# Attention pipeline: second layer norm (x1, bn2, rstd2, xn2) moved one step later and interleaved with the probability splits, with the xn2 transposes reordered on PE and ACT

A Trainium2 kernel in raw Bass, reviewed for correctness before it was run.

## The reference

~~~python
import numpy as np
import jax
import jax.numpy as jnp
def _softmax(x, axis=-1):
    return jax.nn.softmax(x, axis=axis)
def _gelu(x):
    return jax.nn.gelu(x, approximate=True)
def _silu(x):
    return jax.nn.silu(x)
def _sigmoid(x):
    return jax.nn.sigmoid(x)
def _layernorm(x, axis=-1, eps=1e-05):
    m = jnp.mean(x, axis=axis, keepdims=True)
    v = jnp.var(x, axis=axis, keepdims=True)
    return (x - m) / jnp.sqrt(v + eps)
def _scatter_add(tgt, idx, src, axis=0):
    return tgt.at[idx].add(src)
def _segment_sum(src, seg, n):
    return jax.ops.segment_sum(src, seg, n)
kernel_name = 'mk_xattn_ffn_d1_seqx_r4_6b61cf'
def setup_inputs(seed: int=0):
    np.random.seed(seed)
    _w = jnp.asarray
    def _rec_inputs():
        import jax
        import jax.numpy as jnp
        _rk = jax.random.key(seed)
        x = -0.0003929 + 0.9999 * jax.random.normal(jax.random.fold_in(_rk, 1), (16, 512, 256), jnp.float32)
        _lenS = 512 - jax.random.randint(jax.random.fold_in(_rk, 7), (16,), 0, max(1, 512 // 4) + 1, jnp.int32)
        _lenS2 = 1601 - jax.random.randint(jax.random.fold_in(_rk, 8), (16,), 0, max(1, 1601 // 4) + 1, jnp.int32)
        _ctx_1024P = jax.random.normal(jax.random.fold_in(_rk, 11), (16, 16, 256), jnp.float32)
        _ctx_1024c = jax.random.dirichlet(jax.random.fold_in(_rk, 511), 0.3 * jnp.ones((16,), jnp.float32), (16, 1601))
        _ctx_1024t = jnp.einsum('bsk,bkd->bsd', _ctx_1024c, _ctx_1024P)
        _ctx_1024t = _ctx_1024t * jax.lax.rsqrt(jnp.mean(jnp.square(_ctx_1024t)) + 1e-12) * 0.953939
        ctx_1024 = 2.81802e-05 + 1.00001 * (_ctx_1024t + 0.3 * jax.random.normal(jax.random.fold_in(_rk, 611), (16, 1601, 256), jnp.float32))
        _validS = jnp.arange(512)[None, :] < _lenS[:, None]
        _validS2 = jnp.arange(1601)[None, :] < _lenS2[:, None]
        _causal = jnp.tril(jnp.ones((512, 512), dtype=bool))
        mask_BxSxS2_ik1 = jnp.where(jnp.broadcast_to(_validS2[:, None, :], (16, 512, 1601)), 1, 0).astype(jnp.int32)
        return (x, ctx_1024, mask_BxSxS2_ik1)
    x, ctx_1024, mask_BxSxS2_ik1 = _rec_inputs()
    def _L0_xattn_setup():
        import jax, jax.numpy as jnp
        import numpy as np
        B, L, H = (8, 512, 256)
        SCALE = float(np.sqrt(H))
        EPS = 1e-05
        key = jax.random.key(seed)
        ks = jax.random.split(key, 12)
        s = 1.0 / np.sqrt(H)
        return {'queries': jax.random.normal(ks[0], (B, L, H), jnp.float32), 'keys': jax.random.normal(ks[1], (B, L, H), jnp.float32), 'values': jax.random.normal(ks[2], (B, L, H), jnp.float32), 'mask': jax.random.randint(ks[3], (B, L, L), 0, 2, jnp.int32), 'Wq': jax.random.normal(ks[4], (H, H), jnp.float32) * s, 'bq': jnp.zeros((H,), jnp.float32), 'Wk': jax.random.normal(ks[5], (H, H), jnp.float32) * s, 'bk': jnp.zeros((H,), jnp.float32), 'Wv': jax.random.normal(ks[6], (H, H), jnp.float32) * s, 'bv': jnp.zeros((H,), jnp.float32), 'ln_gamma': jnp.ones((H,), jnp.float32), 'ln_beta': jnp.zeros((H,), jnp.float32)}
    _L0_xattn_all = _L0_xattn_setup()
    _L0_xattn_in = {k: v for k, v in _L0_xattn_all.items() if k in ('Wq', 'bq', 'Wk', 'bk', 'Wv', 'bv', 'ln_gamma', 'ln_beta')}
    del _L0_xattn_all
    def _L0_ffn_setup():
        import jax, jax.numpy as jnp
        import numpy as np
        key = jax.random.key(seed)
        ks = jax.random.split(key, 5)
        B, Sq, M, E, H = (4, 512, 256, 8, 1024)
        x = jax.random.normal(ks[0], (B, Sq, M), dtype=jnp.float32)
        wg = jax.random.normal(ks[1], (M, E), dtype=jnp.float32) * (1.0 / np.sqrt(M))
        w1 = jax.random.normal(ks[2], (E, M, H), dtype=jnp.float32) * (1.0 / np.sqrt(M))
        b1 = jnp.zeros((E, H), dtype=jnp.float32)
        w2 = jax.random.normal(ks[3], (E, H, M), dtype=jnp.float32) * (1.0 / np.sqrt(H))
        b2 = jnp.zeros((E, M), dtype=jnp.float32)
        return {'x': x, 'wg': wg, 'w1': w1, 'b1': b1, 'w2': w2, 'b2': b2}
    _L0_ffn_all = _L0_ffn_setup()
    _L0_ffn_in = {k: v for k, v in _L0_ffn_all.items() if k in ('wg', 'w1', 'b1', 'w2', 'b2')}
    del _L0_ffn_all
    return {'x': x, 'ctx_1024': ctx_1024, 'mask_BxSxS2_ik1': mask_BxSxS2_ik1, 'L0_xattn_Wq': _L0_xattn_in['Wq'], 'L0_xattn_bq': _L0_xattn_in['bq'], 'L0_xattn_Wk': _L0_xattn_in['Wk'], 'L0_xattn_bk': _L0_xattn_in['bk'], 'L0_xattn_Wv': _L0_xattn_in['Wv'], 'L0_xattn_bv': _L0_xattn_in['bv'], 'L0_xattn_ln_gamma': _L0_xattn_in['ln_gamma'], 'L0_xattn_ln_beta': _L0_xattn_in['ln_beta'], 'L0_ffn_wg': _L0_ffn_in['wg'], 'L0_ffn_w1': _L0_ffn_in['w1'], 'L0_ffn_b1': _L0_ffn_in['b1'], 'L0_ffn_w2': _L0_ffn_in['w2'], 'L0_ffn_b2': _L0_ffn_in['b2']}
def reference(x, ctx_1024, mask_BxSxS2_ik1, L0_xattn_Wq, L0_xattn_bq, L0_xattn_Wk, L0_xattn_bk, L0_xattn_Wv, L0_xattn_bv, L0_xattn_ln_gamma, L0_xattn_ln_beta, L0_ffn_wg, L0_ffn_w1, L0_ffn_b1, L0_ffn_w2, L0_ffn_b2):
    import jax
    import jax.numpy as jnp
    def _L0_xattn_ref(queries, keys, values, mask, Wq, bq, Wk, bk, Wv, bv, ln_gamma, ln_beta):
        import jax, jax.numpy as jnp
        import numpy as np
        B, L, H = (8, 512, 256)
        SCALE = float(np.sqrt(H))
        EPS = 1e-05
        Q = queries @ Wq + bq
        K = keys @ Wk + bk
        V = values @ Wv + bv
        scores = jnp.einsum('bik,bjk->bij', Q, K) / SCALE
        scores = jnp.where(mask == 0, -jnp.inf, scores)
        probs = jax.nn.softmax(scores, axis=-1)
        context = jnp.einsum('bij,bjk->bik', probs, V)
        mu = jnp.mean(context, axis=-1, keepdims=True)
        var = jnp.var(context, axis=-1, keepdims=True)
        normed = (context - mu) * jax.lax.rsqrt(var + EPS)
        return normed * ln_gamma + ln_beta
    def _L0_ffn_ref(x, wg, w1, b1, w2, b2):
        import jax, jax.numpy as jnp
        import numpy as np
        B, Sq, M = x.shape
        E = wg.shape[1]
        S = B * Sq
        C = S // E
        xt = x.reshape(S, M)
        gates = jax.nn.softmax(xt @ wg, axis=-1)
        expert_idx = jnp.argmax(gates, axis=-1)
        mask1 = jax.nn.one_hot(expert_idx, E, dtype=xt.dtype)
        locations = jnp.cumsum(mask1, axis=0) - 1.0
        pos = jnp.sum(locations * mask1, axis=1).astype(jnp.int32)
        keep = (pos < C).astype(xt.dtype)
        gate_val = jnp.sum(gates * mask1, axis=1) * keep
        slot = expert_idx.astype(jnp.int32) * C + jnp.clip(pos, 0, C - 1)
        disp = jnp.zeros((E * C, M), dtype=xt.dtype).at[slot].add(xt * keep[:, None])
        disp = disp.reshape(E, C, M)
        h = jax.nn.relu(jnp.einsum('ecm,emh->ech', disp, w1) + b1[:, None, :])
        eo = jnp.einsum('ech,ehm->ecm', h, w2) + b2[:, None, :]
        out = eo.reshape(E * C, M)[slot] * gate_val[:, None]
        return out.reshape(B, Sq, M)
    x = x + _L0_xattn_ref(_layernorm(x, axis=-1), ctx_1024, ctx_1024, mask_BxSxS2_ik1, L0_xattn_Wq, L0_xattn_bq, L0_xattn_Wk, L0_xattn_bk, L0_xattn_Wv, L0_xattn_bv, L0_xattn_ln_gamma, L0_xattn_ln_beta)
    x = x + _L0_ffn_ref(_layernorm(x, axis=-1), L0_ffn_wg, L0_ffn_w1, L0_ffn_b1, L0_ffn_w2, L0_ffn_b2)
    return x
_drawn_inputs = setup_inputs
def setup_inputs(seed=0):
    import zlib
    import numpy as np
    out = dict(_drawn_inputs(seed))
    spreads = {'L0_xattn_bq': (0.0, 0.1),
     'L0_xattn_bk': (0.0, 0.8),
     'L0_xattn_bv': (0.0, 0.1),
     'L0_xattn_ln_gamma': (1.0, 0.2),
     'L0_xattn_ln_beta': (0.0, 0.1),
     'L0_ffn_b1': (0.0, 0.481),
     'L0_ffn_b2': (0.0, 0.341)}
    factors = {}
    for name, (base, spread) in spreads.items():
        noise = np.random.default_rng([zlib.crc32(name.encode()), seed]).standard_normal(out[name].shape)
        drawn = base * np.exp(spread * noise) if base else spread * noise
        out[name] = jnp.asarray(drawn.astype(out[name].dtype))
    for name, factor in factors.items():
        out[name] = (out[name] * factor).astype(out[name].dtype)
    return out
~~~

## The kernel before

This version passed the check below.

Parts that the change does not touch are left out, as marked.

~~~python
from contextlib import ExitStack
import concourse.bass as bass
from concourse import mybir
ALU = mybir.AluOpType
ACT = mybir.ActivationFunctionType
AX = mybir.AxisListType
F32 = mybir.dt.float32
F32R = mybir.dt.float32r
BF16 = mybir.dt.bfloat16
I32 = mybir.dt.int32
U32 = mybir.dt.uint32
P = 128
NB, SQ, D = 16, 512, 256
SK = 1601
KT = D // P
QT = SQ // P
NT = NB * QT
JF = SK // P
JR = SK - JF * P
JT = JF + 1
PIECES = [(0, 4), (4, 7), (7, 10), (10, JT)]
CH = 512
NC = (SK + CH - 1) // CH
CW = 2 * ((SK + 2 * NC - 1) // (2 * NC))
SKP = NC * CW
EXPERTS, HID = 8, 1024
TOKENS = NB * SQ
CAP = TOKENS // EXPERTS
ROW = D + 4
SCALE = 1.0 / float(D) ** 0.5
EPS = 1e-5
MASKED = -1e30
NOWHERE = 65536.0
FIRST_STEP, LAST_STEP = -QT, NT + QT
# ... lines 35 to 47 left out
class At:
# ... lines 49 to 58 left out
    def count(self, f):
        v = self.value(f)
        assert not isinstance(v, int) or v > 0, "a wait for nothing"
        return v
    def ahead(self, eng, *fs):
        counts = [self.count(f) for f in fs]
        for n, v in enumerate(counts):
# ... lines 66 to 69 left out
ATTENTION = Pipeline("attention", FIRST_STEP, 2 * QT, 2 * QT, NB // 2 - 2, LAST_STEP)
def tile_ok(t):
    return 0 <= t < NT
def batch_ok(b):
    return 0 <= b < NB
def turn_groups(t):
    out = []
    if tile_ok(t - 1):
        out += [("probs", t - 1, c) for c in range(NC)]
    if tile_ok(t - 3):
        out.append(("xn2", t - 3, 0))
    if tile_ok(t - 2):
        out.append(("attn", t - 2, 0))
    b, r = t // QT + 1, t % QT
    if batch_ok(b):
        out += [("ctx", b, 2 * r), ("ctx", b, 2 * r + 1)]
        if r == 1:
            out += [("xn", b, 0), ("xn", b, 1)]
        if r == 2:
            out += [("qk", b, 0), ("qk", b, 1)]
    return out
def small_groups(t):
    out = []
    if tile_ok(t - 2):
        out.append(("value", t - 2))
# ... lines 95 to 102 left out
SETUP_TURNS = [("setup", 0, n) for n in range(3)]
SPLIT_KINDS = ("probs", "ctx", "qk")
TURNS = SETUP_TURNS + [g for t in range(FIRST_STEP, LAST_STEP + 1) for g in turn_groups(t)]
TURN_NO = {g: n for n, g in enumerate(TURNS)}
SPLITS = {g: n for n, g in enumerate(g for g in TURNS if g[0] in SPLIT_KINDS)}
SETUP_SMALL = [("setup", 0)]
READ_BY_ACT = ("logits",)
SMALLS = SETUP_SMALL + [g for t in range(FIRST_STEP, LAST_STEP + 1) for g in small_groups(t)]
SMALL_NO = {g: n for n, g in enumerate(SMALLS)}
SMALL_READ = {g: n for n, g in enumerate(g for g in SMALLS if g[0] not in READ_BY_ACT)}
# ... lines 113 to 118 left out
def attention(nc, dram, keep):
    with ExitStack() as ctx:
        def sb(name, shape, dt=F32):
            return ctx.enter_context(nc.sbuf_tensor(name, shape, dt))
        def sem(name):
            return ctx.enter_context(nc.semaphore(name))
# ... lines 125 to 201 left out
        scores = ctx.enter_context(nc.psum_tensor("scores", [P, NC, CH], F32))
        turn = [ctx.enter_context(nc.psum_tensor(f"turn{n}", [P, CH], F32)) for n in range(2)]
        outp = ctx.enter_context(nc.psum_tensor("outp", [P, CH], F32))
        small = ctx.enter_context(nc.psum_tensor("small", [P, CH], F32))
        S = {}
# ... lines 207 to 217 left out
        MET = (S["consts"], 14)
# ... lines 219 to 236 left out
        def _(sp):
# ... lines 238 to 254 left out
            def step(at):
# ... lines 256 to 262 left out
                if tile_ok(t + 1):
                    if tile_ok(t):
                        count, = at.ahead(sp, lambda t: t + 1)
                        sp.wait_ge(*MET)
                        sp.wait_ge(S["mask_ready"], count)
                    sp.dma_start(mask_in[:], mask_v[at.value(lambda t: t + 1)]).then_inc(S["mask_in"], 16)
                if tile_ok(t):
                    if tile_ok(t - 4):
                        count, = at.ahead(sp, lambda t: t - 3)
                        sp.wait_ge(*MET)
                        sp.wait_ge(S["x1_done"], count)
                    sp.dma_start(xres[t % 4][:], x_t[at.value(lambda t: t)]).then_inc(xres_in[t % 4], 16)
                if t == -1:
                    sp.wait_ge(S["blank_set"], 3)
# ... lines 277 to 280 left out
                if 0 < nb < NB:
                    turn_full, ctx_hi_done, ctx_lo_done = at.ahead(sp, nth(TURN_NO, ("ctx", nb - 1, 2 * q + 1), t, QT),
                        lambda t: t + QT - 1,
                        lambda t: t + QT - 1)
                    sp.wait_ge(*MET)
                    sp.wait_ge(S["turn_full"], turn_full)
                    sp.wait_ge(S["ctx_hi_done"], ctx_hi_done)
                    sp.wait_ge(S["ctx_lo_done"], ctx_lo_done)
                    load_piece(at.value(lambda t: (t - 2) // QT + 2), q)
                if 0 < b + 2 < NB and r == 3:
                    count, = at.ahead(sp, nth(TURN_NO, ("xn", b + 1, 1), t, QT))
                    sp.wait_ge(*MET)
                    sp.wait_ge(S["turn_full"], count)
                    sp.dma_start(xb[:], x_v[at.value(lambda t: t // QT + 2)]).then_inc(S["x_in"], 16)
            ATTENTION.run(sp, step)
            for n in range(2):
                sp.wait_ge(store_done[n], 16 * NT // 2)
                sp.wait_ge(scatter_done[n], 16 * NT // 2)
        @block.gpsimd
        def _(pool):
            g = nc.gpsimd
            g.memset(ident[:], 0.0).then_inc(S["consts"], 1)
            g.memset(tri[:], 0.0).then_inc(S["consts"], 1)
            g.memset(ones[:], 1.0).then_inc(S["consts"], 1)
            g.memset(halves[:], -0.5).then_inc(S["consts"], 1)
            for n in range(2):
                g.memset(mask_add[n][:, SK:SKP], MASKED).then_inc(S["consts"], 1)
# ... lines 308 to 311 left out
            g.iota(token[:], pattern=[[P, QT]], base=0, channel_multiplier=1,
                   allow_small_or_imprecise_dtypes=True).then_inc(S["consts"], 1)
            pool.wait_ge(S["consts"], 12)
            g.affine_select(out=ident[:], in_=ident[:], compare_op=ALU.not_equal, fill=1.0, base=0,
                            pattern=[[-1, P]], channel_multiplier=1).then_inc(S["consts"], 1)
# ... lines 317 to 320 left out
            g.memset(countb[:], 0.0).then_inc(S["blank_set"], 1)
            pool.wait_ge(S["bcast_in"], 48)
            def low_part(at, b, r):
                j0, j1 = PIECES[r]
                full = min(j1, JF)
                par = b % 2
                pool.wait_ge(S["ctx_hi_done"], at.count(lambda t: t + QT + 1))
                last = g.tensor_tensor(out=ctx_lo[par][:, j0:full, :], in0=ctx_in[:, j0:full, :],
                                       in1=ctx_hi[par][:, j0:full, :].bitcast(F32), op=ALU.subtract)
                if j1 == JT:
                    last = g.tensor_tensor(out=ctx_lo[par][0:JR, JF, :], in0=ctx_in[0:JR, JF, :],
                                           in1=ctx_hi[par][0:JR, JF, :].bitcast(F32), op=ALU.subtract)
                last.then_inc(S["ctx_lo_done"], 1)
            def step(at):
                t, b, r = at.t, at.batch, at.quarter
                if tile_ok(t - 2):
                    pool.wait_ge(S["var1"], at.count(lambda t: t - 1))
                    g.tensor_tensor(out=rstd1[:], in0=ve1[:], in1=halves[:, 0:1], op=ALU.pow).then_inc(S["rstd1"], 1)
                if batch_ok(b + 1) and r == 0:
                    pool.wait_ge(S["varx"], at.count(lambda t: t // QT + 2))
                    g.tensor_tensor(out=rstdx[:], in0=vex[:], in1=halves[:], op=ALU.pow).then_inc(S["rstdx"], 1)
                if tile_ok(t - 2):
                    pool.wait_ge(S["var2"], at.count(lambda t: t - 1))
                    k = (t - 2) // QT % 2
                    g.tensor_tensor(out=row[k][:, (t - 2) % QT, D + 1:D + 2], in0=ve2[:], in1=halves[:, 0:1],
                                    op=ALU.pow).then_inc(S["rstd2"], 1)
                if batch_ok(b - 2) and r == 0:
                    k = b % 2
                    slot_ready, gate_done, token_set = at.ahead(pool, lambda t: t // QT - 1,
                        lambda t: t // QT - 1,
                        lambda t: t // QT - 1)
                    pool.wait_ge(*MET)
                    pool.wait_ge(S["slot_ready"], slot_ready)
                    pool.wait_ge(S["gate_done"], gate_done)
                    pool.wait_ge(S["token_set"], token_set)
                    if b == 2:
                        pool.wait_ge(S["blanks_out"], 16)
                    for i in range(QT):
                        g.indirect_dma_start(
                            out=slots, out_offset=bass.IndirectOffsetOnAxis(ap=slot[k][:, i:i + 1], axis=0),
                            in_=row[k][:, i, :], in_offset=None, bounds_check=TOKENS - 1, oob_is_err=False) \
                            .then_inc(scatter_done[k], 16)
                if batch_ok(b + 1):
                    low_part(at, b + 1, r)
                if tile_ok(t - 1):
                    pool.wait_ge(xres_in[(t - 1) % 4], at.count(lambda t: 16 * ((t - 1) // 4 + 1)))
                    g.tensor_tensor(out=xres[(t - 1) % 4][:], in0=xres[(t - 1) % 4][:], in1=beta_all[:],
                                    op=ALU.add).then_inc(S["xres_beta"], 1)
            ATTENTION.run(pool, step)
        @block.scalar
        def _(act):
            a = nc.scalar
            def evac(at, group, t0, per, out, in_, **kw):
                act.wait_ge(S["turn_full"], at.count(nth(TURN_NO, group, t0, per)))
                a.activation(out, in_, kw.pop("func", ACT.Copy), **kw).then_inc(S["turn_evac"], 1)
            def ctx_high(at, i):
# ... lines 377 to 380 left out
            for n, dst in enumerate((wq_t, wk_t, mqk)):
                act.wait_ge(S["turn_full"], n + 1)
                a.activation(dst[:].rearrange("p k n -> p (k n)"), turn[n % 2][:], ACT.Copy).then_inc(S["turn_evac"], 1)
            def step(at):
                t, b, r = at.t, at.batch, at.quarter
                if tile_ok(t - 1):
                    for c in range(NC):
                        g = ("probs", t - 1, c)
                        bank = turn[TURN_NO[g] % 2]
                        if c < NC - 1:
                            dst, src = probsT_hi[:, 4 * c:4 * c + 4, :].rearrange("p j q -> p (j q)"), bank[:]
                        else:
                            dst, src = probsT_hi[0:JR, JF, :], bank[0:JR, 0:P]
                        evac(at, g, t, 1, dst, src)
                if tile_ok(t - 3):
                    g = ("xn2", t - 3, 0)
                    evac(at, g, t, 1, xn2T[:].rearrange("p k q -> p (k q)"), turn[TURN_NO[g] % 2][:, 0:KT * P])
                if tile_ok(t - 2):
                    g = ("attn", t - 2, 0)
                    evac(at, g, t, 1, attnT[:].rearrange("p k q -> p (k q)"), turn[TURN_NO[g] % 2][:, 0:KT * P])
                if tile_ok(t):
                    act.wait_ge(S["max_neg"], at.count(lambda t: t + 1))
                    a.activation(probs[:], probs[:], ACT.Exp, bias=negmax[:, t % 2:t % 2 + 1], scale=SCALE,
                                 accum_out=rowsum[:, t % 2:t % 2 + 1]).then_inc(S["exp_done"], 1)
                if batch_ok(b + 1):
                    par = (b + 1) % 2
                    ctx_high(at, 2 * r)
                    piece_in(at, act)
                    j0, j1 = PIECES[r]
                    full = min(j1, JF)
                    last = a.activation(ctx_hi[par][:, j0:full, :], ctx_in[:, j0:full, :], ACT.Copy)
                    if j1 == JT:
                        last = a.activation(ctx_hi[par][0:JR, JF, :], ctx_in[0:JR, JF, :], ACT.Copy)
                    last.then_inc(S["ctx_hi_done"], 1)
                    ctx_high(at, 2 * r + 1)
                if tile_ok(t - 1):
                    act.wait_ge(S["sum_inv"], at.count(lambda t: t))
                    act.wait_ge(S["out_full"], at.count(lambda t: t))
                    a.activation(attn[:], outp[:, 0:D], ACT.Copy, scale=rsum[:, (t - 1) % 2:(t - 1) % 2 + 1]) \
                        .then_inc(S["attn_ready"], 1)
                if tile_ok(t - 3):
                    act.wait_ge(S["small_full"], at.count(nth(SMALL_NO, ("logits", t - 3), t)))
                    if (t - 3) % QT == 0 and t - 3 > 0:
                        act.wait_ge(S["below_set"], at.count(lambda t: (t - 3) // QT))
# ... lines 425 to 442 left out
        def _(dve):
            v = nc.vector
            TT, TS, STT = v.tensor_tensor, v.tensor_scalar, v.scalar_tensor_tensor
# ... lines 446 to 456 left out
            dve.wait_ge(S["small_read"], 1)
            dve.wait_ge(S["bcast_in"], 48)
            def low(at, group, t0, per, out, psum, hi, bias=None):
                dve.wait_ge(S["turn_evac"], at.count(nth(TURN_NO, group, t0, per)))
                if bias is None:
                    ins = TT(out=out, in0=psum, in1=hi.bitcast(F32), op=ALU.subtract)
                else:
                    ins = STT(out=out, in0=psum, scalar=bias, in1=hi.bitcast(F32), op0=ALU.add, op1=ALU.subtract)
                ins.then_inc(S["turn_low"], 1)
            def mask_prep(at):
                dve.wait_ge(S["mask_in"], at.count(lambda t: 16 * (t + 2)))
                TS(mask_add[(at.t + 1) % 2][:, 0:SK], mask_in[:], 0.0, MASKED, ALU.is_equal, ALU.mult) \
                    .then_inc(S["mask_ready"], 1)
            def ctx_low(at, i):
                par = (at.batch + 1) % 2
                g = ("ctx", at.batch + 1, i)
                keys = piece_keys(i // 2)
                low(at, g, at.t, QT, ctxT_lo[par][:, i % 2, keys], turn[TURN_NO[g] % 2][:, 0:keys.stop - keys.start],
                    ctxT_hi[par][:, i % 2, keys])
            def norm_tail(at):
                t = at.t
                k, i = (t - 2) // QT % 2, (t - 2) % QT
                dve.wait_ge(S["rstd1"], at.count(lambda t: t - 1))
                dve.wait_ge(S["xres_beta"], at.count(lambda t: t - 1))
                dve.wait_ge(S["scaled_set"], at.count(lambda t: t - 1))
                if i == 0 and (t - 2) // QT >= 2:
                    dve.wait_ge(store_done[k], at.count(lambda t: 16 * QT * ((t - 2) // QT // 2)))
                    dve.wait_ge(scatter_done[k], at.count(lambda t: 16 * QT * ((t - 2) // QT // 2)))
                x1 = row[k][:, i, 0:D]
                STT(out=x1, in0=scaled[:], scalar=rstd1[:], in1=xres[(t - 2) % 4][:],
                    op0=ALU.mult, op1=ALU.add).then_inc(S["x1_done"], 1)
                dve.wait_ge(S["x1_done"], at.count(lambda t: t - 1))
                v.bn_stats(bn2[:], x1).then_inc(S["bn2_set"], 1)
                count, = at.ahead(dve, lambda t: t - 1)
                dve.wait_ge(*MET)
                dve.wait_ge(S["bn2_set"], count)
                v.bn_aggr(mv2[:], bn2[:]).then_inc(S["mv2_set"], 1)
                dve.wait_ge(S["mv2_set"], at.count(lambda t: t - 1))
                v.tensor_copy(row[k][:, i, D:D + 1], mv2[:, 0:1])
                v.tensor_scalar_add(ve2[:], mv2[:, 1:2], EPS).then_inc(S["var2"], 1)
            def step(at):
                t, b, r = at.t, at.batch, at.quarter
                if tile_ok(t - 1):
                    dve.wait_ge(S["exp_done"], at.count(lambda t: t))
                    v.reciprocal(rsum[:, (t - 1) % 2:(t - 1) % 2 + 1], rowsum[:, (t - 1) % 2:(t - 1) % 2 + 1]) \
                        .then_inc(S["sum_inv"], 1)
                    for c in range(NC):
                        g = ("probs", t - 1, c)
                        bank = turn[TURN_NO[g] % 2]
                        if c < NC - 1:
                            sl = lambda a: a[:, 4 * c:4 * c + 4, :].rearrange("p j q -> p (j q)")
                            low(at, g, t, 1, sl(probsT_lo), bank[:], sl(probsT_hi))
                        else:
                            low(at, g, t, 1, probsT_lo[0:JR, JF, :], bank[0:JR, 0:P], probsT_hi[0:JR, JF, :])
                if tile_ok(t):
                    o = t % 2
                    scores_full, mask_ready = at.ahead(dve, lambda t: t + 1,
                        lambda t: t + 1)
                    dve.wait_ge(*MET)
                    dve.wait_ge(S["scores_full"], scores_full)
                    dve.wait_ge(S["mask_ready"], mask_ready)
                    v.tensor_tensor_reduce(out=probs[:].rearrange("p (c w) -> p c w", c=NC), in0=scores[:, :, 0:CW],
                                           in1=mask_add[o][:].rearrange("p (c w) -> p c w", c=NC), scale=1.0,
                                           scalar=-3e38, op0=ALU.add, op1=ALU.max,
                                           accum_out=rowmax[:, o:o + 1]).then_inc(S["max_raw"], 1)
                    kb = kb16[b % 2][:, r:r + 1]
                    dve.wait_ge(S["max_raw"], at.count(lambda t: t + 1))
                    STT(out=fullmax[:, o:o + 1], in0=rowmax[:, o:o + 1], scalar=SCALE, in1=kb,
                        op0=ALU.mult, op1=ALU.add).then_inc(S["max_full"], 1)
                    dve.wait_ge(S["max_full"], at.count(lambda t: t + 1))
                    TT(out=negmax[:, o:o + 1], in0=kb, in1=fullmax[:, o:o + 1], op=ALU.subtract) \
                        .then_inc(S["max_neg"], 1)
                if tile_ok(t + 1):
                    mask_prep(at)
                if batch_ok(b + 1):
                    ctx_low(at, 2 * r)
                if tile_ok(t - 2):
                    dve.wait_ge(S["small_full"], at.count(nth(SMALL_NO, ("value", t - 2), t)))
                    TT(out=value[:], in0=small[:, D:2 * D], in1=bv_all[:], op=ALU.add).then_inc(S["small_read"], 1)
                    dve.wait_ge(S["small_read"], at.count(nth(SMALL_READ, ("value", t - 2), t)))
                    v.bn_stats(bn1[:], value[:]).then_inc(S["bn1_set"], 1)
                    count, = at.ahead(dve, lambda t: t - 1)
                    dve.wait_ge(*MET)
                    dve.wait_ge(S["bn1_set"], count)
                    v.bn_aggr(mv1[:], bn1[:]).then_inc(S["mv1_set"], 1)
                    dve.wait_ge(S["mv1_set"], at.count(lambda t: t - 1))
                    v.tensor_scalar_add(ve1[:], mv1[:, 1:2], EPS).then_inc(S["var1"], 1)
                    STT(out=scaled[:], in0=value[:], scalar=mv1[:, 0:1], in1=gamma_all[:],
                        op0=ALU.subtract, op1=ALU.mult).then_inc(S["scaled_set"], 1)
                if batch_ok(b + 1):
                    ctx_low(at, 2 * r + 1)
                    par = (b + 1) % 2
                    if r == 0:
# ... lines 550 to 553 left out
                        count, = at.ahead(dve, lambda t: t // QT + 2)
                        dve.wait_ge(*MET)
                        dve.wait_ge(S["bnx_set"], count)
                        for i in range(QT):
                            last = v.bn_aggr(mvx[:, i, :], bnx[:, i, :])
                        last.then_inc(S["mvx_set"], 1)
                        dve.wait_ge(S["mvx_set"], at.count(lambda t: t // QT + 2))
                        v.tensor_scalar_add(vex[:], mvx[:, :, 1], EPS).then_inc(S["varx"], 1)
                    if r == 1:
                        dve.wait_ge(S["rstdx"], at.count(lambda t: t // QT + 2))
                        for i in range(QT):
                            last = TS(xb[:, i, :], xb[:, i, :], mvx[:, i, 0:1], rstdx[:, i:i + 1],
                                      ALU.subtract, ALU.mult)
                        last.then_inc(S["xnorm_done"], 1)
                if tile_ok(t - 2):
                    norm_tail(at)
                if batch_ok(b + 1):
                    if r == 2:
                        for m in range(KT):
                            g = ("qk", b + 1, m)
                            low(at, g, t, QT, qkT_lo[par][:, m, :], turn[TURN_NO[g] % 2][:], qkT_hi[par][:, m, :],
                                bias=qbias[:, m:m + 1])
                        dve.wait_ge(S["small_full"], at.count(nth(SMALL_NO, ("keybias", b + 1), t, QT)))
                        TS(kb16[par][:], small[:, 16:16 + QT], bqk[:], SCALE, ALU.add, ALU.mult) \
                            .then_inc(S["small_read"], 1)
                if tile_ok(t - 2):
                    k, i = (t - 2) // QT % 2, (t - 2) % QT
                    dve.wait_ge(S["rstd2"], at.count(lambda t: t - 1))
                    TS(xn2[:], row[k][:, i, 0:D], mv2[:, 0:1], row[k][:, i, D + 1:D + 2], ALU.subtract, ALU.mult) \
                        .then_inc(S["xn2_done"], 1)
                if batch_ok(b - 1) and r == 2:
                    router(at)
                if batch_ok(b - 1) and r == 3:
                    places(at)
            nbatch = lambda t: t // QT
            def router(at):
                k = (at.batch - 1) % 2
                wide = lambda a: a.unsqueeze(2).broadcast_to([P, QT, EXPERTS])
                dve.wait_ge(S["logits_read"], at.count(lambda t: t - 2))
                v.tensor_reduce(best[:], logits[:], AX.X, ALU.max).then_inc(S["best_set"], 1)
                dve.wait_ge(S["best_set"], at.count(nbatch))
                TT(out=below[:], in0=logits[:], in1=wide(best[:]), op=ALU.subtract).then_inc(S["below_set"], 1)
                dve.wait_ge(S["below_set"], at.count(nbatch))
                STT(out=tied[:], in0=below[:], scalar=0.0, in1=rank[:], op0=ALU.is_equal, op1=ALU.mult) \
# ... lines 598 to 602 left out
                if at.batch - 1 > 0:
                    dve.wait_ge(S["token_next"], at.count(lambda t: t // QT - 1))
                v.tensor_copy(row[k][:, :, D + 3], token[:]).then_inc(S["token_set"], 1)
                dve.wait_ge(S["token_set"], at.count(nbatch))
                v.tensor_scalar_add(token[:], token[:], float(SQ)).then_inc(S["token_next"], 1)
            def places(at):
                k = (at.batch - 1) % 2
                dve.wait_ge(S["small_full"], at.count(nth(SMALL_NO, ("places", at.batch - 1), at.t, QT)))
                TT(out=placed[:], in0=small[:, 32:32 + QT * EXPERTS].rearrange("p (i e) -> p i e", e=EXPERTS),
                   in1=onehot[:], op=ALU.mult).then_inc(S["small_read"], 1)
                v.tensor_reduce(added[:], onehot[:].rearrange("p i e -> p e i"), AX.X, ALU.add) \
                    .then_inc(S["added_set"], 1)
                dve.wait_ge(S["small_read"], at.count(nth(SMALL_READ, ("places", at.batch - 1), at.t, QT)))
                v.tensor_reduce(place[:], placed[:], AX.X, ALU.add).then_inc(S["place_set"], 1)
                dve.wait_ge(S["added_set"], at.count(nbatch))
                TT(out=count[:], in0=count[:], in1=added[:], op=ALU.add).then_inc(S["count_set"], 1)
                dve.wait_ge(S["place_set"], at.count(nbatch))
                TS(base[:], pick[:], -float(CAP), float(EXPERTS * CAP), ALU.mult, ALU.add).then_inc(S["base_set"], 1)
                TS(over[:], place[:], float(CAP), NOWHERE, ALU.is_ge, ALU.mult).then_inc(S["over_set"], 1)
                dve.wait_ge(S["count_set"], at.count(lambda t: t // QT + 1))
                v.tensor_copy(countb[:], count[:]).then_inc(S["countb_set"], 1)
                dve.wait_ge(S["base_set"], at.count(nbatch))
                TT(out=slotf[:], in0=base[:], in1=place[:], op=ALU.add).then_inc(S["part_set"], 1)
                dve.wait_ge(S["over_set"], at.count(nbatch))
                dve.wait_ge(S["part_set"], at.count(nbatch))
                TT(out=slot[k][:], in0=slotf[:], in1=over[:], op=ALU.add).then_inc(S["slot_ready"], 1)
                dve.wait_ge(S["gates_done"], at.count(nbatch))
                v.tensor_reduce(gsum[:], gates[:], AX.X, ALU.add).then_inc(S["gsum_set"], 1)
                dve.wait_ge(S["gsum_set"], at.count(nbatch))
                v.reciprocal(row[k][:, :, D + 2], gsum[:]).then_inc(S["gate_done"], 1)
            ATTENTION.run(dve, step)
        @block.tensor
        def _(pe):
            mm = nc.tensor.matmul
            def turn_bank(at, group, t0, per):
                n = TURN_NO[group]
                before = TURNS[n - 2]
# ... lines 640 to 646 left out
                else:
                    pe.wait_ge(S["turn_evac"], at.count(shifted(lambda g: TURN_NO[g] + 1)))
                return turn[n % 2]
            def small_free(at, group, t0, per=1):
                before = SMALLS[SMALL_NO[group] - 1]
                def prior(t):
                    g = SMALLS[nth(SMALL_NO, group, t0, per)(t) - 2]
                    assert g[0] == before[0]
                    return g[1] + 1 if g[0] in READ_BY_ACT else SMALL_READ[g] + 1
                pe.wait_ge(S["logits_read" if before[0] in READ_BY_ACT else "small_read"], at.count(prior))
            def three(out, w_hi, w_lo, m_hi, m_lo, first, last):
                mm(out, w_hi, m_hi, start=first, stop=False)
# ... lines 659 to 669 left out
            for m in range(KT):
                for k in range(KT):
                    last = mm(turn[0][:, m * D:m * D + D], wq_t[:, k, m * P:m * P + P], wk_t[:, k, :],
                              start=(k == 0), stop=(k == KT - 1))
            last.then_inc(S["turn_full"], 1)
            pe.wait_ge(S["setup_done"], 1)
            for w, vec, at0 in ((wk_t, bq, 0), (wq_t, bk, KT)):
# ... lines 677 to 684 left out
            def score_chunk(at, c):
# ... lines 686 to 692 left out
                if r == 0 and c == NC - 1:
                    pe.wait_ge(S["turn_low"], at.count(nth(SPLITS, ("ctx", b, 2 * c + 1), t, QT)))
                sl = slice(c * CW, c * CW + CW)
                q = slice(r * P, r * P + P)
# ... lines 697 to 701 left out
            def probs_turn(at, c):
# ... lines 703 to 706 left out
                for j in range(4 * c, min(4 * c + 4, JT)):
                    n = P if j < JF else JR
                    o = (j - 4 * c) * P
                    last = nc.tensor.transpose(bank[0:n, o:o + P], probs[:, j * P:j * P + n], ident[:])
                last.then_inc(S["turn_full"], 1)
            def attend(at, j0, j1):
                t = at.t
# ... lines 714 to 719 left out
                for j in range(j0, j1):
                    n = P if j < JF else JR
                    if j % 4 == 0:
                        pe.wait_ge(S["turn_low"], at.count(nth(SPLITS, ("probs", t - 1, j // 4), t)))
                    last = three(outp[:, 0:D], probsT_hi[0:n, j, :], probsT_lo[0:n, j, :],
                                 ctx_hi[par][0:n, j, :], ctx_lo[par][0:n, j, :], j == 0, j == JT - 1)
                if j1 == JT:
                    last.then_inc(S["out_full"], 1)
            def ctx_turn(at, i):
                bank = turn_bank(at, ("ctx", at.batch + 1, i), at.t, QT)
                k, (j0, j1) = i % 2, PIECES[i // 2]
                for j in range(j0, j1):
                    n = P if j < JF else JR
                    o = (j - j0) * P
                    last = nc.tensor.transpose(bank[:, o:o + n], ctx_in[0:n, j, k * P:k * P + P], ident[0:n, 0:n])
                last.then_inc(S["turn_full"], 1)
            def step(at):
                t, b, r = at.t, at.batch, at.quarter
                for c in range(NC):
                    if tile_ok(t):
                        score_chunk(at, c)
                    if tile_ok(t - 1):
                        probs_turn(at, c)
                if tile_ok(t - 1):
                    attend(at, 0, 4)
                if tile_ok(t - 3):
                    pe.wait_ge(S["xn2_done"], at.count(lambda t: t - 2))
                    bank = turn_bank(at, ("xn2", t - 3, 0), t, 1)
                    for k in range(KT):
                        last = nc.tensor.transpose(bank[:, k * P:k * P + P], xn2[:, k * P:k * P + P], ident[:])
                    last.then_inc(S["turn_full"], 1)
                if tile_ok(t - 2):
                    pe.wait_ge(S["attn_ready"], at.count(lambda t: t - 1))
                    bank = turn_bank(at, ("attn", t - 2, 0), t, 1)
                    for k in range(KT):
                        last = nc.tensor.transpose(bank[:, k * P:k * P + P], attn[:, k * P:k * P + P], ident[:])
                    last.then_inc(S["turn_full"], 1)
                if tile_ok(t - 1):
                    attend(at, 4, 6)
                if batch_ok(b + 1):
                    piece_in(at, pe)
                    ctx_turn(at, 2 * r)
                if tile_ok(t - 1):
                    attend(at, 6, 8)
                if tile_ok(t - 2):
                    pe.wait_ge(S["turn_evac"], at.count(nth(TURN_NO, ("attn", t - 2, 0), t)))
                    small_free(at, ("value", t - 2), t)
                    for k in range(KT):
                        last = mm(small[:, D:2 * D], attnT[:, k, :], wv[:, k, :], start=(k == 0), stop=(k == KT - 1))
                    last.then_inc(S["small_full"], 1)
                if tile_ok(t - 1):
                    attend(at, 8, 10)
                if batch_ok(b + 1):
                    ctx_turn(at, 2 * r + 1)
                if tile_ok(t - 1):
                    attend(at, 10, JT)
                if tile_ok(t - 3):
                    pe.wait_ge(S["turn_evac"], at.count(nth(TURN_NO, ("xn2", t - 3, 0), t)))
                    small_free(at, ("logits", t - 3), t)
                    for k in range(KT):
                        last = mm(small[:, 0:EXPERTS], xn2T[:, k, :], wg[:, k, :], start=(k == 0), stop=(k == KT - 1))
                    last.then_inc(S["small_full"], 1)
                if batch_ok(b + 1):
                    if r == 1:
                        pe.wait_ge(S["xnorm_done"], at.count(lambda t: t // QT + 2))
                        for k in range(KT):
                            bank = turn_bank(at, ("xn", b + 1, k), t, QT)
                            for i in range(QT):
                                last = nc.tensor.transpose(bank[:, i * P:i * P + P], xb[:, i, k * P:k * P + P],
                                                           ident[:])
                            last.then_inc(S["turn_full"], 1)
                    if r == 2:
                        pe.wait_ge(S["turn_evac"], at.count(nth(TURN_NO, ("xn", b + 1, 1), t, QT)))
                        for m in range(KT):
                            bank = turn_bank(at, ("qk", b + 1, m), t, QT)
                            for k in range(KT):
                                last = mm(bank[:], mqk[:, k, m * P:m * P + P], xnT[:, k, :],
                                          start=(k == 0), stop=(k == KT - 1))
                            last.then_inc(S["turn_full"], 1)
                        small_free(at, ("keybias", b + 1), t, QT)
                        for i in range(QT):
# ... lines 801 to 818 left out
LAG = 2
HB = HID // P
SG = 512
GROUPS = CAP // SG
ST = SG // P
UNITS = EXPERTS * GROUPS * HB
PER = GROUPS * HB
EXPERT_PIPE = Pipeline("experts", -HB, PER, PER, EXPERTS - 2, UNITS + LAG + 1)
def experts(nc, dram, keep):
    with ExitStack() as ctx:
        def sb(name, shape, dt=F32):
            return ctx.enter_context(nc.sbuf_tensor(name, shape, dt))
        def sem(name):
            return ctx.enter_context(nc.semaphore(name))
# ... lines 833 to 853 left out
        hps = [ctx.enter_context(nc.psum_tensor(f"hps{n}", [P, SG], F32)) for n in range(2)]
        xps = [ctx.enter_context(nc.psum_tensor(f"xps{n}", [P, SG], F32)) for n in range(KT)]
        acc = [ctx.enter_context(nc.psum_tensor(f"acc{n}", [P, SG], F32)) for n in range(ST)]
        S = {}
# ... lines 858 to 861 left out
        MET = (S["b1_in"], 16)
# ... lines 863 to 961 left out
        def _(dve):
            v = nc.vector
            TT, TS, STT = v.tensor_tensor, v.tensor_scalar, v.scalar_tensor_tensor
# ... lines 965 to 1068 left out
def build(nc, x, ctx_in, mask, wq, bq, wk, bk, wv, bv, gamma, beta, wg, w1, b1, w2, b2, out):
    dram = dict(x=x, ctx=ctx_in, mask=mask, wq=wq, bq=bq, wk=wk, bk=bk, wv=wv, bv=bv, gamma=gamma, beta=beta,
                wg=wg, w1=w1, b1=b1, w2=w2, b2=b2, out=out,
                slots=nc.dram_tensor("slots", [TOKENS, ROW], F32, kind="Internal").ap())
    with nc.sbuf_tensor("ident", [P, P], F32) as ident:
# ... lines 1074 to 1076 left out
_INS = ["x", "ctx_1024", "mask_BxSxS2_ik1", "L0_xattn_Wq", "L0_xattn_bq", "L0_xattn_Wk", "L0_xattn_bk",
        "L0_xattn_Wv", "L0_xattn_bv", "L0_xattn_ln_gamma", "L0_xattn_ln_beta", "L0_ffn_wg", "L0_ffn_w1",
        "L0_ffn_b1", "L0_ffn_w2", "L0_ffn_b2"]
def kernel(**inputs):
# ... lines 1081 to 1085 left out
    for name in _INS:
        a = _np.ascontiguousarray(inputs[name])
        arrays[f"in_{name}"] = a
        args.append(nc.dram_tensor(f"in_{name}", a.shape, mybir.dt.from_np(a.dtype), kind="ExternalInput").ap())
    out = nc.dram_tensor("out", (NB, SQ, D), F32, kind="ExternalOutput").ap()
# ... lines 1091 to 1094 left out
~~~

## The change

The residual and second-norm chain of a tile used to run as one serial block at the end of a VectorE step, stalling on each of its small results. It now runs at the start of the next step, one instruction between each pair of probability low-part splits, so that each wait is hidden behind useful work. GpSimd computes rstd2 first in its step. The xn2 transposes move behind the value matmul, between the two context turns, with `turn_groups`, PE and ACT all following the same new order.

~~~diff
--- before.py
+++ after.py
@@ -75,15 +75,17 @@
 def turn_groups(t):
     out = []
     if tile_ok(t - 1):
         out += [("probs", t - 1, c) for c in range(NC)]
-    if tile_ok(t - 3):
-        out.append(("xn2", t - 3, 0))
     if tile_ok(t - 2):
         out.append(("attn", t - 2, 0))
     b, r = t // QT + 1, t % QT
     if batch_ok(b):
-        out += [("ctx", b, 2 * r), ("ctx", b, 2 * r + 1)]
+        out.append(("ctx", b, 2 * r))
+    if tile_ok(t - 3):
+        out.append(("xn2", t - 3, 0))
+    if batch_ok(b):
+        out.append(("ctx", b, 2 * r + 1))
         if r == 1:
             out += [("xn", b, 0), ("xn", b, 1)]
         if r == 2:
             out += [("qk", b, 0), ("qk", b, 1)]
@@ -332,19 +334,19 @@
                                            in1=ctx_hi[par][0:JR, JF, :].bitcast(F32), op=ALU.subtract)
                 last.then_inc(S["ctx_lo_done"], 1)
             def step(at):
                 t, b, r = at.t, at.batch, at.quarter
+                if tile_ok(t - 3):
+                    pool.wait_ge(S["var2"], at.count(lambda t: t - 2))
+                    k = (t - 3) // QT % 2
+                    g.tensor_tensor(out=row[k][:, (t - 3) % QT, D + 1:D + 2], in0=ve2[:], in1=halves[:, 0:1],
+                                    op=ALU.pow).then_inc(S["rstd2"], 1)
                 if tile_ok(t - 2):
                     pool.wait_ge(S["var1"], at.count(lambda t: t - 1))
                     g.tensor_tensor(out=rstd1[:], in0=ve1[:], in1=halves[:, 0:1], op=ALU.pow).then_inc(S["rstd1"], 1)
                 if batch_ok(b + 1) and r == 0:
                     pool.wait_ge(S["varx"], at.count(lambda t: t // QT + 2))
                     g.tensor_tensor(out=rstdx[:], in0=vex[:], in1=halves[:], op=ALU.pow).then_inc(S["rstdx"], 1)
-                if tile_ok(t - 2):
-                    pool.wait_ge(S["var2"], at.count(lambda t: t - 1))
-                    k = (t - 2) // QT % 2
-                    g.tensor_tensor(out=row[k][:, (t - 2) % QT, D + 1:D + 2], in0=ve2[:], in1=halves[:, 0:1],
-                                    op=ALU.pow).then_inc(S["rstd2"], 1)
                 if batch_ok(b - 2) and r == 0:
                     k = b % 2
                     slot_ready, gate_done, token_set = at.ahead(pool, lambda t: t // QT - 1,
                         lambda t: t // QT - 1,
@@ -391,11 +393,8 @@
                             dst, src = probsT_hi[:, 4 * c:4 * c + 4, :].rearrange("p j q -> p (j q)"), bank[:]
                         else:
                             dst, src = probsT_hi[0:JR, JF, :], bank[0:JR, 0:P]
                         evac(at, g, t, 1, dst, src)
-                if tile_ok(t - 3):
-                    g = ("xn2", t - 3, 0)
-                    evac(at, g, t, 1, xn2T[:].rearrange("p k q -> p (k q)"), turn[TURN_NO[g] % 2][:, 0:KT * P])
                 if tile_ok(t - 2):
                     g = ("attn", t - 2, 0)
                     evac(at, g, t, 1, attnT[:].rearrange("p k q -> p (k q)"), turn[TURN_NO[g] % 2][:, 0:KT * P])
                 if tile_ok(t):
@@ -411,8 +410,12 @@
                     last = a.activation(ctx_hi[par][:, j0:full, :], ctx_in[:, j0:full, :], ACT.Copy)
                     if j1 == JT:
                         last = a.activation(ctx_hi[par][0:JR, JF, :], ctx_in[0:JR, JF, :], ACT.Copy)
                     last.then_inc(S["ctx_hi_done"], 1)
+                if tile_ok(t - 3):
+                    g = ("xn2", t - 3, 0)
+                    evac(at, g, t, 1, xn2T[:].rearrange("p k q -> p (k q)"), turn[TURN_NO[g] % 2][:, 0:KT * P])
+                if batch_ok(b + 1):
                     ctx_high(at, 2 * r + 1)
                 if tile_ok(t - 1):
                     act.wait_ge(S["sum_inv"], at.count(lambda t: t))
                     act.wait_ge(S["out_full"], at.count(lambda t: t))
@@ -462,8 +465,17 @@
                     ins = TT(out=out, in0=psum, in1=hi.bitcast(F32), op=ALU.subtract)
                 else:
                     ins = STT(out=out, in0=psum, scalar=bias, in1=hi.bitcast(F32), op0=ALU.add, op1=ALU.subtract)
                 ins.then_inc(S["turn_low"], 1)
+            def probs_low(at, c):
+                t = at.t
+                g = ("probs", t - 1, c)
+                bank = turn[TURN_NO[g] % 2]
+                if c < NC - 1:
+                    sl = lambda a: a[:, 4 * c:4 * c + 4, :].rearrange("p j q -> p (j q)")
+                    low(at, g, t, 1, sl(probsT_lo), bank[:], sl(probsT_hi))
+                else:
+                    low(at, g, t, 1, probsT_lo[0:JR, JF, :], bank[0:JR, 0:P], probsT_hi[0:JR, JF, :])
             def mask_prep(at):
                 dve.wait_ge(S["mask_in"], at.count(lambda t: 16 * (t + 2)))
                 TS(mask_add[(at.t + 1) % 2][:, 0:SK], mask_in[:], 0.0, MASKED, ALU.is_equal, ALU.mult) \
                     .then_inc(S["mask_ready"], 1)
@@ -472,43 +484,44 @@
                 g = ("ctx", at.batch + 1, i)
                 keys = piece_keys(i // 2)
                 low(at, g, at.t, QT, ctxT_lo[par][:, i % 2, keys], turn[TURN_NO[g] % 2][:, 0:keys.stop - keys.start],
                     ctxT_hi[par][:, i % 2, keys])
-            def norm_tail(at):
-                t = at.t
-                k, i = (t - 2) // QT % 2, (t - 2) % QT
-                dve.wait_ge(S["rstd1"], at.count(lambda t: t - 1))
-                dve.wait_ge(S["xres_beta"], at.count(lambda t: t - 1))
-                dve.wait_ge(S["scaled_set"], at.count(lambda t: t - 1))
-                if i == 0 and (t - 2) // QT >= 2:
-                    dve.wait_ge(store_done[k], at.count(lambda t: 16 * QT * ((t - 2) // QT // 2)))
-                    dve.wait_ge(scatter_done[k], at.count(lambda t: 16 * QT * ((t - 2) // QT // 2)))
-                x1 = row[k][:, i, 0:D]
-                STT(out=x1, in0=scaled[:], scalar=rstd1[:], in1=xres[(t - 2) % 4][:],
-                    op0=ALU.mult, op1=ALU.add).then_inc(S["x1_done"], 1)
-                dve.wait_ge(S["x1_done"], at.count(lambda t: t - 1))
-                v.bn_stats(bn2[:], x1).then_inc(S["bn2_set"], 1)
-                count, = at.ahead(dve, lambda t: t - 1)
-                dve.wait_ge(*MET)
-                dve.wait_ge(S["bn2_set"], count)
-                v.bn_aggr(mv2[:], bn2[:]).then_inc(S["mv2_set"], 1)
-                dve.wait_ge(S["mv2_set"], at.count(lambda t: t - 1))
-                v.tensor_copy(row[k][:, i, D:D + 1], mv2[:, 0:1])
-                v.tensor_scalar_add(ve2[:], mv2[:, 1:2], EPS).then_inc(S["var2"], 1)
             def step(at):
                 t, b, r = at.t, at.batch, at.quarter
                 if tile_ok(t - 1):
                     dve.wait_ge(S["exp_done"], at.count(lambda t: t))
                     v.reciprocal(rsum[:, (t - 1) % 2:(t - 1) % 2 + 1], rowsum[:, (t - 1) % 2:(t - 1) % 2 + 1]) \
                         .then_inc(S["sum_inv"], 1)
-                    for c in range(NC):
-                        g = ("probs", t - 1, c)
-                        bank = turn[TURN_NO[g] % 2]
-                        if c < NC - 1:
-                            sl = lambda a: a[:, 4 * c:4 * c + 4, :].rearrange("p j q -> p (j q)")
-                            low(at, g, t, 1, sl(probsT_lo), bank[:], sl(probsT_hi))
-                        else:
-                            low(at, g, t, 1, probsT_lo[0:JR, JF, :], bank[0:JR, 0:P], probsT_hi[0:JR, JF, :])
+                    probs_low(at, 0)
+                if tile_ok(t - 3):
+                    k, i = (t - 3) // QT % 2, (t - 3) % QT
+                    x1 = row[k][:, i, 0:D]
+                    dve.wait_ge(S["rstd1"], at.count(lambda t: t - 2))
+                    dve.wait_ge(S["xres_beta"], at.count(lambda t: t - 2))
+                    dve.wait_ge(S["scaled_set"], at.count(lambda t: t - 2))
+                    if i == 0 and (t - 3) // QT >= 2:
+                        dve.wait_ge(store_done[k], at.count(lambda t: 16 * QT * ((t - 3) // QT // 2)))
+                        dve.wait_ge(scatter_done[k], at.count(lambda t: 16 * QT * ((t - 3) // QT // 2)))
+                    STT(out=x1, in0=scaled[:], scalar=rstd1[:], in1=xres[(t - 3) % 4][:],
+                        op0=ALU.mult, op1=ALU.add).then_inc(S["x1_done"], 1)
+                if tile_ok(t - 1):
+                    probs_low(at, 1)
+                if tile_ok(t - 3):
+                    dve.wait_ge(S["x1_done"], at.count(lambda t: t - 2))
+                    v.bn_stats(bn2[:], x1).then_inc(S["bn2_set"], 1)
+                if tile_ok(t - 1):
+                    probs_low(at, 2)
+                if tile_ok(t - 3):
+                    bn2_set, = at.ahead(dve, lambda t: t - 2)
+                    dve.wait_ge(*MET)
+                    dve.wait_ge(S["bn2_set"], bn2_set)
+                    v.bn_aggr(mv2[:], bn2[:]).then_inc(S["mv2_set"], 1)
+                if tile_ok(t - 1):
+                    probs_low(at, 3)
+                if tile_ok(t - 3):
+                    dve.wait_ge(S["mv2_set"], at.count(lambda t: t - 2))
+                    v.tensor_scalar_add(ve2[:], mv2[:, 1:2], EPS).then_inc(S["var2"], 1)
+                    v.tensor_copy(row[k][:, i, D:D + 1], mv2[:, 0:1])
                 if tile_ok(t):
                     o = t % 2
                     scores_full, mask_ready = at.ahead(dve, lambda t: t + 1,
                         lambda t: t + 1)
@@ -525,8 +538,13 @@
                         op0=ALU.mult, op1=ALU.add).then_inc(S["max_full"], 1)
                     dve.wait_ge(S["max_full"], at.count(lambda t: t + 1))
                     TT(out=negmax[:, o:o + 1], in0=kb, in1=fullmax[:, o:o + 1], op=ALU.subtract) \
                         .then_inc(S["max_neg"], 1)
+                if tile_ok(t - 3):
+                    k, i = (t - 3) // QT % 2, (t - 3) % QT
+                    dve.wait_ge(S["rstd2"], at.count(lambda t: t - 2))
+                    TS(xn2[:], row[k][:, i, 0:D], mv2[:, 0:1], row[k][:, i, D + 1:D + 2], ALU.subtract, ALU.mult) \
+                        .then_inc(S["xn2_done"], 1)
                 if tile_ok(t + 1):
                     mask_prep(at)
                 if batch_ok(b + 1):
                     ctx_low(at, 2 * r)
@@ -564,10 +582,8 @@
                         for i in range(QT):
                             last = TS(xb[:, i, :], xb[:, i, :], mvx[:, i, 0:1], rstdx[:, i:i + 1],
                                       ALU.subtract, ALU.mult)
                         last.then_inc(S["xnorm_done"], 1)
-                if tile_ok(t - 2):
-                    norm_tail(at)
                 if batch_ok(b + 1):
                     if r == 2:
                         for m in range(KT):
                             g = ("qk", b + 1, m)
@@ -575,13 +591,8 @@
                                 bias=qbias[:, m:m + 1])
                         dve.wait_ge(S["small_full"], at.count(nth(SMALL_NO, ("keybias", b + 1), t, QT)))
                         TS(kb16[par][:], small[:, 16:16 + QT], bqk[:], SCALE, ALU.add, ALU.mult) \
                             .then_inc(S["small_read"], 1)
-                if tile_ok(t - 2):
-                    k, i = (t - 2) // QT % 2, (t - 2) % QT
-                    dve.wait_ge(S["rstd2"], at.count(lambda t: t - 1))
-                    TS(xn2[:], row[k][:, i, 0:D], mv2[:, 0:1], row[k][:, i, D + 1:D + 2], ALU.subtract, ALU.mult) \
-                        .then_inc(S["xn2_done"], 1)
                 if batch_ok(b - 1) and r == 2:
                     router(at)
                 if batch_ok(b - 1) and r == 3:
                     places(at)
@@ -741,14 +752,8 @@
                     if tile_ok(t - 1):
                         probs_turn(at, c)
                 if tile_ok(t - 1):
                     attend(at, 0, 4)
-                if tile_ok(t - 3):
-                    pe.wait_ge(S["xn2_done"], at.count(lambda t: t - 2))
-                    bank = turn_bank(at, ("xn2", t - 3, 0), t, 1)
-                    for k in range(KT):
-                        last = nc.tensor.transpose(bank[:, k * P:k * P + P], xn2[:, k * P:k * P + P], ident[:])
-                    last.then_inc(S["turn_full"], 1)
                 if tile_ok(t - 2):
                     pe.wait_ge(S["attn_ready"], at.count(lambda t: t - 1))
                     bank = turn_bank(at, ("attn", t - 2, 0), t, 1)
                     for k in range(KT):
@@ -766,8 +771,14 @@
                     small_free(at, ("value", t - 2), t)
                     for k in range(KT):
                         last = mm(small[:, D:2 * D], attnT[:, k, :], wv[:, k, :], start=(k == 0), stop=(k == KT - 1))
                     last.then_inc(S["small_full"], 1)
+                if tile_ok(t - 3):
+                    pe.wait_ge(S["xn2_done"], at.count(lambda t: t - 2))
+                    bank = turn_bank(at, ("xn2", t - 3, 0), t, 1)
+                    for k in range(KT):
+                        last = nc.tensor.transpose(bank[:, k * P:k * P + P], xn2[:, k * P:k * P + P], ident[:])
+                    last.then_inc(S["turn_full"], 1)
                 if tile_ok(t - 1):
                     attend(at, 8, 10)
                 if batch_ok(b + 1):
                     ctx_turn(at, 2 * r + 1)
~~~

## The check

The check is the build for the chip, then a run in the instruction-level simulator with its race detector on. The run must end, and the outputs must be finite and agree with the reference within bounds. The ways it can end:

A. it passes
B. a data race: two accesses to the same memory (SBUF, PSUM or DRAM) that nothing orders, a PSUM bank conflict among them
C. a semaphore race: a wait that different increments can meet, or an increment or clear that is not ordered with a wait and can change what the wait sees
D. deadlock or hang: instructions wait on each other for ever, whether the build finds the cycle, the simulator stops, or the run times out
E. NaN or inf turns up in an output or on the way
F. wrong values: finite, but they differ from the reference by more than the check allows
G. a read of memory that was never written or still holds another tile's data, or an access out of bounds
H. the build refuses the kernel: no space, an operand or instruction that the hardware rules do not allow, or a check of the builder such as low-precision accumulation
I. the chip stops the program with an error

## The review, before the run

**Turn order and banks.** The new list per step is probs 0–3, attn, ctx 2r, xn2, ctx 2r+1, then xn or qk. PE issues in that order and ACT evacuates in that order, so `turn_full` and `turn_evac` counts agree. DVE splits still run probs, ctx, ctx, qk, matching `SPLITS`. Four steps give 16+4+4+8+2+2 = 36 turns, which is even, so bank parity holds over a loop trip of eight steps. xn2 takes the bank attn used and waits for its evacuation; ctx 2r+1 waits for the low split of ctx 2r. Safe.

**Counts.** Tile u needs count u+1. For tile t-3 the waits on `rstd1`, `xres_beta`, `scaled_set`, `x1_done`, `var2` and `rstd2` all use t-2. The `store_done`/`scatter_done` guard uses (t-3)//QT and first fires at t = 11 inside the loop body, as it should.

**Deadlock.** DVE step t needs `rstd1` from pool step t-1, which needs `var1` from DVE step t-1. Pool's order rstd2, rstd1, rstdx matches DVE's order var2, var1, varx. SP's xres reload needs x1 of tile t-4, now made in DVE step t-1 before `mask_prep`, for which SP already waits. PE's xn2 needs DVE work placed after `scores_full`. The store lines are not shown. The old order ruled out a store of tile t-2 ahead of the mask load, and tile t-3 still works. No cycle found.

**Single buffers.**
- `rstd1`: the pool rewrite waits `var1`, which follows the x1 read on DVE. Safe.
- `scaled`: rewritten after x1 in the same step, behind the `x1_done` wait. Safe.
- `ve2`: DVE waits `rstd2` before the next write. Safe.
- `mv2`, `bn2`: DVE only, with waits between. Safe.
- `row[k]` column D: its copy now follows the `var2` increment. For batch B the last copy is in step 4B+6, `slot_ready` comes in step 4B+7 and the scatter in 4B+8. Safe.
- `xn2T`, `attnT`: the next evacuation waits for a later `turn_full`. Safe.

**`xn2`, the place that deserves the least trust.** There is one buffer. DVE writes it with `TS(xn2[:], ...)` and PE reads it in the transposes. No semaphore is dedicated to the write-after-read, so it rests on whatever DVE happens to wait for.

In the old order PE ran xn2, attn, value, and DVE wrote the next xn2 after waiting `small_full` for that step's value. That wait covered the transposes even in the drain.

Now the transposes follow the value matmul on PE. DVE's next write comes before the next step's value wait. In steady state `probs_low` of the next step covers it: its `turn_evac` wait implies later PE turns than xn2. That needs `tile_ok(t - 1)`.

With NT = 64, step 64 still has probs(63). There DVE writes xn2(61), then waits `small_full` for value(62). PE issues value(62), then the transposes of xn2(61).

In step 65 `tile_ok(64)` is false, so there is no `exp_done` wait and no `probs_low`, and no score work either. DVE waits on:
- `rstd1`, `xres_beta`, `scaled_set`
- `x1_done`, `bn2_set`, `mv2_set`, `rstd2`

Then it writes xn2(62). Every one of these is raised by DVE or pool. Pool in steps 64 and 65 waits only on DVE counts, its own `consts` and the xres load, since `low_part` is off (b+1 = 17). ACT does wait for the transposes, but DVE waits on nothing from ACT there: the router's `logits_read` wait is at step 66.

So the write of xn2(62) and PE's read of xn2(61) are unordered. Step 66 repeats this with xn2(63) against xn2(62).

In time the transposes probably finish first, because the DVE/pool chain is long. Values would then be right and only the race detector would object. The Trainium skill's overview page says engines run independently and only semaphores order them.

**Numerics.** Operands and operations are unchanged.

Chances: A 15, B 75, C 2, D 4, E 0.5, F 1.5, G 1, H 0.5, I 0.5.

Forecast: B

## The result

The version failed with a data race.

~~~text
RaceCondition: Single-core race (core 0)
WRITE(xn2) without proper synchronization with prior op READ(xn2) which is PE instruction #6179, but this WRITE is only synchronized with PE instructions through #6178.
Prior Instruction I-6842 :  PE Matmult wait:S[turn_low]>=416 out=[dt.float32@turn1_set:[[512, 128], [1, 128]]] in=[dt.float32@ident_set:[[128, 128], [1, 128]], dt.float32@xn2_set:[[256, 128], [1, 128]]] start_tensor_calc=True stop_tensor_calc=True is_transpose=True tile_size=(128, 128) tile_position=(0, 0) 
Current Instruction I-3651 : DVE TensorScalarPtr wait:S[rstd2]>=63 out=[dt.float32@xn2_set:[[256, 128], [1, 256]]] in=[dt.float32@row1_set+520:[[1040, 128], [1, 256]], dt.float32@mv2_set:[[2, 128], [1, 1]], dt.float32@row1_set+777:[[1040, 128], [1, 1]]] op0=AluOpType.subtract reverse0=False op1=AluOpType.mult reverse1=False apply_transpose=False is_tensor_scalar_addr=False is_scalar_tensor_tensor=False is_tensor_tensor_scan=False negate_second_output=False  update:S[xn2_done]++1
  F
~~~

## The repair

A later version passed the same check. Against the failing version:

~~~diff
--- before.py
+++ after.py
@@ -535,18 +535,20 @@
                     kb = kb16[b % 2][:, r:r + 1]
                     dve.wait_ge(S["max_raw"], at.count(lambda t: t + 1))
                     STT(out=fullmax[:, o:o + 1], in0=rowmax[:, o:o + 1], scalar=SCALE, in1=kb,
                         op0=ALU.mult, op1=ALU.add).then_inc(S["max_full"], 1)
                     dve.wait_ge(S["max_full"], at.count(lambda t: t + 1))
                     TT(out=negmax[:, o:o + 1], in0=kb, in1=fullmax[:, o:o + 1], op=ALU.subtract) \
                         .then_inc(S["max_neg"], 1)
                 if tile_ok(t - 3):
                     k, i = (t - 3) // QT % 2, (t - 3) % QT
+                    if tile_ok(t - 4):
+                        dve.wait_ge(S["turn_full"], at.count(nth(TURN_NO, ("xn2", t - 4, 0), t)))
                     dve.wait_ge(S["rstd2"], at.count(lambda t: t - 2))
                     TS(xn2[:], row[k][:, i, 0:D], mv2[:, 0:1], row[k][:, i, D + 1:D + 2], ALU.subtract, ALU.mult) \
                         .then_inc(S["xn2_done"], 1)
                 if tile_ok(t + 1):
                     mask_prep(at)
                 if batch_ok(b + 1):
                     ctx_low(at, 2 * r)
                 if tile_ok(t - 2):
                     dve.wait_ge(S["small_full"], at.count(nth(SMALL_NO, ("value", t - 2), t)))
~~~

## Why

**The fault.** `xn2` is one buffer. VectorE writes it with `TS(xn2[:], ...)` and PE reads it in the two xn2 transposes. Before the next write, VectorE must know that those reads are over. The failing version has no wait for that purpose.

**What covered it before the change.** PE ran xn2(t-3), then attn(t-2), then value(t-2). VectorE wrote the next `xn2` late in the step, after `dve.wait_ge(S["small_full"], ... ("value", t - 2) ...)`. PE had passed the transposes by then, in every step.

**What the change did.** The transposes moved behind the value matmul, so waiting for value(t-2) no longer covers them. The write moved to an early place in the next step. What remains in that step ahead of the write is `probs_low`, guarded by `if tile_ok(t - 1):`, and the `scores_full` wait, guarded by `if tile_ok(t):`. The `turn_evac` wait of `probs_low` for probs(t-1) covers every earlier turn, xn2(t-4) included. That cover ends when the tiles run out.

**The trip in the message.** The write waits for `S[rstd2]>=63`. The code waits for t-2, so t = 65 and the write is xn2 of tile 62.

The read waits for `S[turn_low]>=416`. The split turns number 256 probs, 128 ctx and 32 qk, which is 416. The wait is therefore for the very last split, probs(63, 3). The turn two places after it is xn2(61), in step 64: probs(63, 3), attn(62), xn2(61).

The whole list has 3 + 256 + 64 + 64 + 128 + 32 + 32 = 579 turns. It ends with xn2(61), attn(63), xn2(62), xn2(63), so xn2(61) is number 575. That is odd, which agrees with `turn1_set`. The `xn2_set` operand has no offset, so this is the k = 0 transpose.

**Order of events.**
- In step 64 VectorE writes xn2(61), then waits `small_full` for value(62). PE issues value(62), then the transposes of xn2(61).
- In step 65 `tile_ok(64)` is false, so there is no `probs_low` and no `scores_full` wait. VectorE waits only on counts raised by itself and GpSimd, then writes xn2(62).

VectorE's last knowledge of PE thus ends just before the transposes. That fits "only synchronized with PE instructions through #6178" against a read at #6179. The output does not say whether #6178 is the value matmul or a separate wait behind it.

By the same count, step 66 (xn2(63) against the read of xn2(62)) has the same gap. The tool stopped at the first.

**The repair.** Before the write it adds, under `if tile_ok(t - 4):`, the line `dve.wait_ge(S["turn_full"], at.count(nth(TURN_NO, ("xn2", t - 4, 0), t)))`. `nth` gives the turn number plus one, as `small_free` shows by subtracting 2 to reach the group before. In step 65 the wait is for 576.

PE raises `turn_full` on the last transpose of each xn2 turn, and the Trainium skill's TensorE page says matmuls complete in program order. The count therefore covers both transposes.

This is a cure: it adds the missing write-after-read edge in every step. Where `probs_low` runs, the edge was already implied. The guard skips only the first write, which has no read before it. It adds no cycle, since PE's turn in the previous step does not depend on this write, and the run passed. The diff holds nothing else.

**Not settled.** Restoring the transposes to their place before the value matmul would, by the code, also restore the cover. That is not run.

## On a chip

The missing order is real on a chip too: the skill's overview says engines run in parallel and meet only through semaphores, so a late PE could transpose rows of tile 62 as tile 61 and give the router wrong logits. By the code the window is wide, because VectorE must first pass through several waits on itself and GpSimd, so the transposes would probably be done in time. No run shown settles this.

## The review in hindsight

The review was right in letter, buffer, step and tiles. What decided it was not stopping at the steady-state cover but asking what that cover needs ("That needs `tile_ok(t - 1)`") and then listing the waits that VectorE passes in step 65 before the write and asking which engines raise them.

One safe-list line is too broad: "xn2 takes the bank attn used and waits for its evacuation." That fails in a step that has attn and xn2 with no ctx turn between them. In step 64 there is no ctx turn, so the bank's previous user is probs(63, 3). The tool shows this with `wait:S[turn_low]>=416` on the transpose. The bank was safe all the same, and the slip did not touch the forecast.

## What to carry to other kernels

When a reader is moved behind another instruction on its engine, look for waits elsewhere that covered the reader only because of the old order. For each single buffer, name the wait that orders the next write after the last read, and check which `tile_ok` guard that wait stands under. Then walk the drain steps one by one, since a cover borrowed from another tile's work can vanish there. A wait on the count that the last read itself raises on completion, placed before the write, does not lean on another tile's work; check its number and its guard as well.
